# A change to a kernel

A Trainium2 kernel in raw Bass. Each change is traced through the code before it is run; then its result is given, and at the end why.

## The inputs

The reference program's inputs, by name, type and shape:

~~~text
L0_attn_x: float32 [8, 256, 128]
L0_attn_ln_g: float32 [128]
L0_attn_ln_b: float32 [128]
L0_attn_w1_w: float32 [128, 128]
L0_attn_w1_b: float32 [128]
L0_attn_v1_w: float32 [128, 128]
L0_attn_v1_b: float32 [128]
L0_attn_w2_w: float32 [128, 128]
L0_attn_w2_b: float32 [128]
L0_attn_conv_w: float32 [128, 1, 3]
L0_attn_A_log: float32 [128, 16]
L0_attn_D_skip: float32 [128]
L0_attn_W_dt: float32 [128, 128]
L0_attn_b_dt: float32 [128]
L0_attn_W_B: float32 [128, 16]
L0_attn_W_C: float32 [128, 16]
L0_ffn_Wqkv: float32 [6, 128, 3072]
L0_ffn_q_scale: float32 [6, 64]
L0_ffn_k_scale: float32 [6, 64]
L0_ffn_Wo: float32 [6, 1024, 128]
L0_ffn_ln_g: float32 [6, 128]
L0_ffn_ln_b: float32 [6, 128]
L0_ffn_W1: float32 [6, 128, 682]
L0_ffn_b1: float32 [6, 682]
L0_ffn_W2: float32 [6, 341, 128]
L0_ffn_b2: float32 [6, 128]
~~~

## The kernel

This version passes the check below. Parts that the changes do not touch are left out, as marked.

~~~python
from contextlib import ExitStack
import numpy as np
import concourse.bass as bass
from concourse import mybir
F32 = mybir.dt.float32
BF16 = mybir.dt.bfloat16
F32R = mybir.dt.float32r
ALU = mybir.AluOpType
ACT = mybir.ActivationFunctionType
AX = mybir.AxisListType
P = 128
BATCH, SEQ = 8, 256
HEADS, DH = 16, 64
PAIRS = HEADS // 2
WIN = 32
NWIN = SEQ // WIN
CHUNK_SEQS = 2
COLS = CHUNK_SEQS * SEQ
CHUNKS = BATCH // CHUNK_SEQS
# ... lines 20 to 26 left out
EPS = 1e-5
SUBSTEPS = PAIRS
RING = 11
POOL_BANKS = 7
SCORES_LAG = SUBSTEPS + 2
SCORES_REST_LAG = SCORES_LAG
SCALE_LAG = SCORES_LAG
OFF_LAG = SCORES_LAG + 1
EXP_LAG = SCORES_LAG + 2
TURN_LAG = SCORES_LAG + 3
VALUES_LAG = SCORES_LAG + 4
VALUES_REST_LAG = SCORES_LAG + 4
KEPT_LAG = SCORES_LAG + 4
V_LAG = 1
SPREAD_LAG = SCORES_LAG
PROBS = 2
GROUPS = HEADS // 4
W_V, W_COLS = 2 * P, 3 * P + WIN
ITEM_WINS = CHUNK_SEQS * NWIN
NORM_ROWS = 2 * GROUPS
C_IDENT, C_CENTER, C_MEAN, C_SUMSEL = 0, P, 2 * P, 2 * P + 1
C_TABLES = C_SUMSEL + 64
C_STAY = C_TABLES + 4 * SEQ
C_MASK = C_STAY
C_SPREAD = C_MASK + NWIN * 2 * WIN
C_END = C_SPREAD + GROUPS * (P + WIN)
V_QS, V_KS, V_G, V_B, V_B2, V_BA, V_BG, V_END = 0, 1, 2, 3, 4, 5, 8, 11
M_G, M_B, M_W1B, M_V1B, M_W2B, M_D, M_BDT, M_CONV, M_ALOG, M_END = 0, 1, 2, 3, 4, 5, 6, 7, 10, 26
def norm_row(p, which):
    return 32 * (2 * (p % 2) + which) + 2 * (p // 2)
class Waits:
    def __init__(self, engine):
        self.engine, self.passed = engine, {}
    def wait_ge(self, sem, value):
        if value > self.passed.get(sem, 0):
            self.passed[sem] = value
            self.engine.wait_ge(sem, value)
ITEMS = DEPTH * CHUNKS
# ... lines 65 to 71 stand in the diff
        n, p = divmod(t, SUBSTEPS)
        self.t, self.n, self.p = t, n, p
        self.now = (n, p) if n < ITEMS else None
        self.added = self.lagging(t, 1)
        self.scores = self.group(t, SCORES_LAG)
        self.scores_rest = self.group(t, SCORES_REST_LAG)
        self.values_rest = self.group(t, VALUES_REST_LAG)
        self.scale = self.group(t, SCALE_LAG)
        self.off = self.group(t, OFF_LAG)
        self.exps = self.group(t, EXP_LAG)
        self.turn = self.group(t, TURN_LAG)
        self.values = self.group(t, VALUES_LAG)
        self.kept = self.group(t, KEPT_LAG)
        self.v = self.lagging(t, V_LAG)
        self.norms = self.item(t, 8)
        self.norms_back = self.item(t, 9)
        self.couple = None
        if p % 2 == 0:
            m, couple = (n, p // 2 - 1) if p else (n - 1, PAIRS // 2 - 1)
            if 0 <= m < ITEMS and couple >= 0:
                self.couple = (m, couple)
        self.spread = self.group(t, SPREAD_LAG)
        self.out_first = next(((self.item(t, at), i) for i, at in ((0, 17),) if self.item(t, at) is not None), None)
        self.out_last = self.item(t, 21)
        self.center = self.item(t, 22)
        self.var = self.item(t, 23)
        self.root = self.item(t, 24)
        self.gates = self.item(t, 25)
        self.values_of = next(((self.item(t, at), js) for at, js in ((26, (0,)), (27, (1, 2))) if self.item(t, at) is not None), None)
        self.ffn_out = self.item(t, 28)
        self.load = (n // CHUNKS + 1, p) if self.now and n % CHUNKS == CHUNKS - 1 and n // CHUNKS + 1 < DEPTH else None
        behind = self.lagging(t, 2)
        self.load_split = None
        if behind and behind[0] % CHUNKS == CHUNKS - 1 and behind[0] // CHUNKS + 1 < DEPTH:
            self.load_split = (behind[0] // CHUNKS + 1, behind[1])
        self.first_split = p + 2 if n == 0 and p + 2 < PAIRS else None
        self.enter = (n + 1, p - 2) if n + 1 < CHUNKS and p in (2, 3, 4) else None
        self.split = n + 1 if n < ITEMS - 1 and p == SUBSTEPS - 2 else None
    def lagging(self, t, lag):
        n, p = divmod(t - lag, SUBSTEPS)
# ... lines 112 to 124 stand in the diff
    first = {SUBSTEPS * ITEMS: [("setup", 0, 0)]}
    for t in range(SUBSTEPS * ITEMS + 2, FIRST_STATE):
        for c in range(CHUNKS):
            due = 1 + (t - half_step(c)) * PREP_RATE[c][0] // PREP_RATE[c][1] if t >= half_step(c) else 0
            while prepare[c] and PREP_STAGES + 1 - len(prepare[c]) < due:
                first.setdefault(t, []).append(prepare[c].pop(0))
            while t >= half_step(c) and prepare[c] and prepare[c][0][2] in (1, 3, 8, 10, 15, 19, 20):
                first.setdefault(t, []).append(prepare[c].pop(0))
    first.setdefault(FIRST_STATE - 1, []).extend(prepare.pop(0))
    chains = {("prepare", c): prepare[c] for c in range(1, CHUNKS)}
# ... lines 135 to 141 stand in the diff
        room = SIDES_BESIDE
        for chain in sorted(chains, key=lambda chain: (chain[0] == "start", chain[0] == "prepare", chain[1])):
            if not room or not chains[chain] or s < begin.get(chain, 0):
                continue
            part = chains[chain][0]
            taken = BANK_READERS.get((part[0], part[2]), ())
            if not all(reader in done for reader in ring[-2:][:len(taken)]) and len(ring) >= 2:
                continue
            slots.setdefault(s, []).append(chains[chain].pop(0))
            done.add(part)
            ring += [(part[0], part[1], reader) for reader in taken]
            room -= 1
        for c in range(1, CHUNKS):
            assert s < STATES * c - 3 or not chains["prepare", c]
    assert not any(chains.values())
    last = [("added", CHUNKS - 1, s) for s in range(STATES - 3, STATES)] + [("finish", CHUNKS - 1, i) for i in range(FINISH_STAGES)]
    beside, behind = {}, {}
    for engine, late in SIDE_LATE.items():
        own = {t: list(parts) for t, parts in first.items()}
        rest = []
        for s in range(STATES * CHUNKS + late):
            at = own.setdefault(host[s], []) if s < len(host) else rest
            if s < STATES * CHUNKS:
                at.append(("state",) + divmod(s, STATES))
            at += slots.get(s - late, [])
        beside[engine], behind[engine] = own, rest + last
    second = {}
    for c in range(CHUNKS):
# ... lines 170 to 177 stand in the diff
SIDE_LATE = {"PE": 2, "DVE": 0, "ACT": 1, "POOL": 0}
BESIDE, SCAN_ORDER = parts_beside()
class Banks:
    def __init__(self):
        self.of, self.before, self.last, self.written, self.filled = {}, {}, {}, {}, {}
        self.around(2)
        for c in range(CHUNKS):
            self.use(("turn", c), "x_kept", c + 1)
        for k in range(STACKS):
            self.around(POOL_BANKS)
            self.stack(k)
            if k == 0:
                for what in SCAN_ORDER["PE"]:
                    self.part(what)
    def around(self, banks):
        self.banks, self.next, self.written = banks, 0, {}
    def use(self, key, sem, value):
        at = self.next
        self.next = (at + 1) % self.banks
        self.of[key], self.before[key], self.filled[key] = at, self.last.get(at), self.written.get(at, False)
        self.last[at] = (sem, value)
        self.written[at] = key[0] in ("proj", "v", "spread", "scores", "project", "ffn_out", "center", "var")\
            or key[0] in ("gate", "value") and HIDDEN_CUTS[key[3]][1] == P
    def index(self, key):
        return self.of[key]
    def free(self, key):
        return self.before[key]
    def norm(self, key):
        self.use(("center", key), "ln_kept", LN_ORDER[key] + 1)
    def var(self, key):
        self.use(("var", key), "ln_var_kept", LN_ORDER[key] + 1)
    def stack(self, k):
        if k == 0:
            self.norm(("enter", k, 0))
            self.var(("enter", k, 0))
        for st in PLAN:
            g = k * ITEMS
            if st.now:
                n, p = st.now
                self.use(("proj", k, n, p, 0), "cos_q", (g + n) * PAIRS + p + 1)
            if st.spread:
                n, group = st.spread
                self.use(("spread", k, n, group), "k_inv_kept", (g + n) * GROUPS + group + 1)
# ... lines 221 to 223 left out
            if st.scores:
                n, group = st.scores
                for seq in range(CHUNK_SEQS):
                    self.use(("scores", k, n, group, seq), "k_norms_off", ((g + n) * GROUPS + group) * 2 + seq + 1)
# ... lines 228 to 247 left out
            if st.values:
                n, group = st.values
                for j in range(4):
                    self.use(("att", k, n, group, j), "att_kept", ((g + n) * GROUPS + group) * 4 + j + 1)
# ... lines 252 to 258 left out
    def part(self, what):
# ... lines 260 to 273 left out
        elif kind == "prepare":
# ... lines 275 to 302 left out
v_projected v_kept norm_spread k_inv_kept mask_set scored k_norms_off row_max max_off q_norms_off exponent row_sum row_inv
probs_done probs_turned valued att_kept out_projected att_added gate_done gelu_done value_done hidden_done
# ... lines 305 to 312 left out
def macaron_kernel(nc, x_in, consts_in, vec_in, mvec_in, wqkv_in, wo_in, w1_in, w2_in,
                   mw_in, wb_in, out):
    ctx = ExitStack()
    with ctx:
        def sb(name, shape, dt=F32):
            return ctx.enter_context(nc.sbuf_tensor(name, shape, dt))
        def bank(name):
            return ctx.enter_context(nc.psum_tensor(name, [P, COLS], F32))
        S = {name: ctx.enter_context(nc.semaphore(name)) for name in SEMS}
# ... lines 322 to 330 left out
        xs = sb("xs", [P, 2, COLS])
# ... lines 332 to 334 left out
        xs_hi = sb("xs_hi", [P, 2, COLS], F32R)
        xs_lo = sb("xs_lo", [P, 2, COLS], F32R)
        spread_sel = sb("spread_sel", [P, GROUPS, P + WIN], F32R)
# ... lines 338 to 340 left out
        qk_ring = [sb("q_ring", [P, RING, COLS]), sb("k_ring", [P, RING, COLS])]
        v_buf = sb("v_buf", [P, 2, 2 * NWIN, 4 * DH])
        squares = sb("squares", [P, 4, COLS])
        layer_tables = sb("layer_tables", [P, 4, SEQ])
        sines = sb("sines", [P, 2, 2, COLS])
        partner = sb("partner", [P, 2, 2, COLS])
        norm_t = sb("norm_t", [P, ITEM_WINS, WIN])
        q_scale8 = sb("q_scale8", [P, 2, GROUPS, ITEM_WINS])
        k_inv = sb("k_inv", [P, WIN + COLS])
        inv_norm = k_inv[:, WIN:]
        inv_parts = sb("inv_parts", [P, COLS], F32R)
        att = sb("att", [P, PAIRS, COLS])
        row_max = sb("row_max", [P, 2, ITEM_WINS])
        row_sum = sb("row_sum", [P, 2, ITEM_WINS])
        probs = sb("probs", [P, PROBS, CHUNK_SEQS * COLS])
        probs_t = sb("probs_t", [P, 2, CHUNK_SEQS * COLS])
        centered = sb("centered", [P, COLS])
        rstd = sb("rstd", [P, COLS])
        var_t = norm_t
        hidden = sb("hidden", [P, len(HIDDEN_CUTS), COLS])
# ... lines 361 to 365 left out
        stage_v = qk_ring[0][:, 0:4, :].rearrange("p r (h d) -> p (r h) d", d=P)
        stage_out = v_buf[:, 0, 0:NWIN, :].rearrange("p w (h d) -> p (w h) d", d=P)
        first_raw = att[:, PAIRS // 2:, :].rearrange("p a (b c) -> p (a b) c", c=2 * P)
        first_raw_v = probs_t.rearrange("p i c -> p (i c)")[:, 0:PAIRS * (W_COLS - W_V)].rearrange("p (a c) -> p a c", a=PAIRS)
        out_tiles = out.rearrange("b (h p) d -> p (b h) d", p=P)
        raw_words = wqkv_raw.rearrange("p i c -> p (i c)")
        mw = raw_words[:, 0:4 * P].rearrange("p (m n) -> p m n", m=4)
        wbc = raw_words[:, 4 * P:5 * P]
        mvec = sb("mvec", [P, M_END])
        neg_a = sb("neg_a", [P, STATES])
        row_sel = sb("row_sel", [P, 2 * STATES], F32R)
        base = [sines[:, c // 2, c % 2, :] for c in range(CHUNKS)]
        padded = partner.rearrange("p i a c -> p (i a c)")[:, 0:CHUNK_SEQS * (SEQ + 2)].rearrange("p (s t) -> p s t", s=CHUNK_SEQS)
        v_tiles = [v_buf[:, i, 2 * j:2 * j + 2, :].rearrange("p w c -> p (w c)") for i in range(2) for j in range(NWIN)]
        tiles = [qk_ring[k][:, i, :] for i in range(RING) for k in (0, 1)] + v_tiles[NWIN:]
        prep_tiles = [[squares[:, j, :] for j in range(4)], v_tiles[0:4], [att[:, j, :] for j in range(4)]]
        m_xn, m_centered, m_square, m_turned = ([prep_tiles[c % 3][j] for c in range(CHUNKS)] for j in range(4))
        m_z, m_e, m_ln, m_corr = m_xn, m_centered, m_square, m_turned
        m_u, m_dt, m_dtu, m_gate = ([(v_tiles[4:8] + tiles)[4 * c + j] for c in range(CHUNKS)] for j in range(4))
        decay, hc, c_kept, hstate, m_y = tiles[12:16], tiles[16:20], tiles[20:23], tiles[23:26], v_tiles[0:2]
        bc = [wqkv_hi[:, 2:, :].rearrange("p a c -> p (a c)")[:, c * COLS:(c + 1) * COLS] for c in range(CHUNKS)]
        b_bank, c_bank, acc_bank = general[2:4], general[4:6], [general[6], sums]
        def mcol(i):
            return mvec[:, i:i + 1]
        def vcol(layer, i):
            return vec[:, layer * V_END + i:layer * V_END + i + 1]
        def chunk(c):
            return x[:, c * COLS:(c + 1) * COLS]
        def by_seq(a):
            return a.rearrange("p (s t) -> p s t", s=CHUNK_SEQS)
        def both(a):
            return a.unsqueeze(1).broadcast_to([P, CHUNK_SEQS, SEQ])
        def slot_of(n, p):
            return (n * PAIRS + p) % RING
        def cube(y):
            return y.rearrange("p (w k) -> p w k", k=2 * WIN)
        def spread_keys(y):
            return y.unsqueeze(2).broadcast_to([P, ITEM_WINS, 2 * WIN])
        def raw_loads(k, layer, p):
            return (k * (DEPTH - 1) + layer - 1) * len(range(p % 3, PAIRS, 3)) + p // 3 + 1
        def raw_of(p):
            return [(slice(0, W_COLS), wqkv_raw[:, p % 3, :])]
        def first_raw_of(p):
# ... lines 409 to 414 stand in the diff
        for k in range(STACKS):
            count += 1
            SHIFTED["enter", k, 0] = count
            for st in PLAN:
                for key in (("att", k, st.out_last), ("ffn", k, st.ffn_out), ("enter", k, st.enter[0] if st.enter and st.enter[1] == 2 else None)):
                    if key[2] is not None and key[2] not in (range(ITEMS - CHUNKS, ITEMS) if key[0] == "ffn" else ()):
                        count += 1
                        SHIFTED[key] = count
        def shifted_for(k, n):
            return SHIFTED["enter", k, n] if n < CHUNKS else SHIFTED["ffn", k, n - CHUNKS]
        def sync_program(e):
            w = Waits(e)
            e.dma_start(consts[:, :], consts_in[:, 0:C_STAY]).then_inc(S["consts_loaded"], 16)
            e.dma_start(recast[:, 0:C_END - C_STAY], consts_in[:, C_STAY:]).then_inc(S["recast_loaded"], 16)
            e.dma_start(vec[:, :], vec_in).then_inc(S["vec_loaded"], 16)
            e.dma_start(stage_v, x_in.rearrange("b (h p) d -> p (b h) d", p=P)).then_inc(S["x_loaded"], 16)
            sync_stack(e, w, 0)
            sync_stack(e, w, 1)
            for c in range(CHUNKS):
                w.wait_ge(S["out_kept"], c + 1)
                e.dma_start(out_tiles[:, 4 * c:4 * c + 4, :], stage_out[:, 4 * c:4 * c + 4, :]).then_inc(S["out_stored"], 16)
            w.wait_ge(S["out_stored"], 16 * CHUNKS)
        def sync_stack(e, w, k):
            if k == 0:
                store_bases(e, w, k)
            if k == 0:
                w.wait_ge(S["bf16_consts"], 1)
            w.wait_ge(S["out_projected"], k * ITEMS * 2)
            e.dma_start(first_raw, wqkv_in[0][:, :, 0:W_V]).then_inc(S["first_loaded"], 16)
            e.dma_start(first_raw_v, wqkv_in[0][:, :, W_V:]).then_inc(S["first_loaded"], 16)
            load_wo(e, w, k, 0)
            load_w1(e, w, k, 0)
            load_w2(e, w, k, 0)
            if k:
                store_bases(e, w, k)
                meet(w)
            for st in PLAN:
                if st.now:
# ... lines 453 to 468 left out
            for c in range(CHUNKS):
# ... lines 470 to 472 left out
                e.dma_start(base[c], base_dram[:, c * COLS:(c + 1) * COLS]).then_inc(S[f"base{c}_loaded"], 16)
        def store_bases(e, w, k):
            for c in range(CHUNKS):
# ... lines 476 to 479 left out
                e.dma_start(base_dram[:, c * COLS:(c + 1) * COLS], chunk(c)).then_inc(S[f"base{c}_stored"], 16)
# ... lines 481 to 549 left out
        def pe_out(e, w, k, n, i):
# ... lines 551 to 553 left out
            w.wait_ge(S["att_kept"], (m * GROUPS + OUT_PAIRS[i][-1] // 2 + 1) * 4)
# ... lines 555 to 557 left out
        def pe_values(e, w, k, n, group, blocks):
            m = k * ITEMS + n
            i = m * GROUPS + group
            w.wait_ge(S["probs_turned"], i + 1)
# ... lines 562 to 566 left out
            for kb in blocks:
                width = 2 * WIN if kb < NWIN - 1 else WIN
                for seq in range(CHUNK_SEQS):
                    for q in range(4):
                        h = head_at(q, seq)
                        lhs = v_buf[32 * q:32 * q + 32, n % 2, seq * NWIN + kb, group * DH:(group + 1) * DH]
                        at = seq * COLS + kb * 64 + WIN
                        rhs = probs_t[32 * q:32 * q + 32, i % 2, at:at + width]
                        o = g[2 * seq + h // 2][DH * (h % 2):DH * (h % 2) + DH, kb * WIN:kb * WIN + width]
# ... lines 576 to 578 left out
        def pe_scores(e, w, k, n, group, windows):
# ... lines 580 to 583 left out
            g = [general_of(("scores", k, n, group, seq)) for seq in range(CHUNK_SEQS)]
            if windows[0] == 0:
                for seq in range(CHUNK_SEQS):
                    key = ("scores", k, n, group, seq)
                    if BANKS.filled[key]:
                        w.wait_ge(S["mask_set"], MASKED[key])
                    else:
                        pe_bank(w, key)
                        e.matmul(g[seq][:, :], ident_bf[:, :], mask_bf[:, :], start=True, stop=False, skip_group_check=True)
            for win in windows:
                for seq in range(CHUNK_SEQS):
                    for q in range(4):
                        h = head_at(q, seq)
                        slot, r0 = slot_of(n, 2 * group + h // 2), DH * (h % 2)
                        t0, back = seq * SEQ + win * WIN, WIN if win else 0
                        qw = qk_ring[0][r0:r0 + DH, slot, t0:t0 + WIN]
                        kw = qk_ring[1][r0:r0 + DH, slot, t0 - back:t0 + WIN]
                        o = g[seq][32 * q:32 * q + 32, win * 2 * WIN + WIN - back:(win + 1) * 2 * WIN]
                        done = e.matmul(o, qw, kw, start=False, stop=True, skip_group_check=True)
            if windows[-1] == NWIN - 1:
                done.then_inc(S["scored"], 1)
# ... lines 605 to 613 left out
        def pe_spread(e, w, k, n, group):
            g = pe_bank(w, ("spread", k, n, group))
            w.wait_ge(S["inv_parts"], k * ITEMS + n + 1)
            for seq in range(CHUNK_SEQS):
                sel, cut = spread_sel[:, group, seq * WIN:seq * WIN + P], slice(seq * SEQ, (seq + 1) * SEQ)
                done = e.matmul(g[:, cut], sel, inv_parts[:, cut], start=seq == 0, stop=True, skip_group_check=True)
            done.then_inc(S["norm_spread"], 1)
        def pe_v(e, w, k, n, p):
# ... lines 622 to 625 left out
            for seq in range(CHUNK_SEQS):
                cut, cols = slice(seq * SEQ, (seq + 1) * SEQ), slice(W_V + seq * WIN, W_V + seq * WIN + P)
                e.matmul(g[:, cut], wqkv_lo[:, p, cols], xs_hi[:, r, cut], start=seq == 0, stop=False, skip_group_check=True)
# ... lines 629 to 692 left out
        def vector_program(e):
# ... lines 694 to 696 left out
            e.tensor_copy(spread_sel[:, :, :], recast[:, C_SPREAD - C_MASK:C_END - C_STAY].rearrange("p (g c) -> p g c", g=GROUPS))
            w.wait_ge(S["consts_loaded"], 16)
            e.tensor_copy(ident_bf[:, :], ident).then_inc(S["bf16_consts"], 1)
            e.tensor_tensor(row_sel[:, :], ident[:, 0:2 * STATES], ident[:, 2 * STATES:4 * STATES], ALU.add).then_inc(S["m_sel"], 1)
# ... lines 701 to 708 left out
        def dve_var(e, w, key):
# ... lines 710 to 715 left out
            e.tensor_scalar(var_t[:, :, 0:1], var_t[:, :, 0:1], EPS, None, ALU.add).then_inc(S["ln_var_turned"], 1)
# ... lines 717 to 732 left out
        def dve_rotate(e, w, k, n, p, which):
# ... lines 734 to 743 left out
            if held >= 0:
                w.wait_ge(S["scored"], (k * ITEMS + held // PAIRS) * GROUPS + held % PAIRS // 2 + 1)
            e.tensor_tensor(by_seq(qk_ring[which][:, slot_of(n, p), :]), g, both(layer_tables[:, 2 * which, :]), ALU.mult).then_inc(S[f"cos_{side}"], 1)
# ... lines 747 to 752 left out
        def dve_v(e, w, k, n, p):
            m, half = k * ITEMS + n, p % 2
            w.wait_ge(S["v_projected"], m * PAIRS + p + 1)
            if n >= 2:
                w.wait_ge(S["valued"], (m - 2) * GROUPS + p // 2 + 1)
            at = p // 2 * DH + half * WIN
            e.transpose(v_buf[:, n % 2, :, at:at + WIN], general_of(("v", k, n, p)).rearrange("p (w c) -> p w c", c=WIN))\
                .then_inc(S["v_kept"], 1)
        def dve_split_tokens(e, w, k, n):
            m = k * ITEMS + n
            w.wait_ge(S["xs_hi"], m + 1)
            e.tensor_tensor(xs_lo[:, n % 2, :], xs[:, 1, :], xs_hi[:, n % 2, :].bitcast(F32), ALU.subtract).then_inc(S["xs_lo"], 1)
        def dve_out(e, w, k, n, i):
            m, c = k * ITEMS + n, n % CHUNKS
            w.wait_ge(S["out_projected"], m * 2 + i + 1)
            w.wait_ge(S["shifted"], shifted_for(k, n))
            w.wait_ge(S["att_added"], m * 2 + i)
            e.tensor_tensor(chunk(c), chunk(c), general_of(("project", k, n, i))[:, :], ALU.add).then_inc(S["att_added"], 1)
        def dve_norms(e, w, k, n):
            m = k * ITEMS + n
            w.wait_ge(S["squares_summed"], (m + 1) * (PAIRS // 2))
            w.wait_ge(S["k_norms_turned"], m)
            w.wait_ge(S["ln_rstd_turned"], turned["roots"])
            e.transpose(norm_t.rearrange("p w h -> p (w h)"), sums[:, :]).then_inc(S["sums_kept"], 1)
            w.wait_ge(S["sums_kept"], m + 1)
            e.tensor_scalar(norm_t[:, :, 0:NORM_ROWS], norm_t[:, :, 0:NORM_ROWS], 1e-24, None, ALU.max).then_inc(S["sums_turned"], 1)
            w.wait_ge(S["sums_turned"], m + 1)
            e.reciprocal(norm_t[:, :, 0:NORM_ROWS], norm_t[:, :, 0:NORM_ROWS]).then_inc(S["sums_inverted"], 1)
        def dve_norms_back(e, w, k, n):
            m = k * ITEMS + n
            w.wait_ge(S["k_root"], m + 1)
            root, low, high = (norm_t[:, :, i * NORM_ROWS:(i + 1) * NORM_ROWS] for i in range(3))
            e.tensor_copy(high.bitcast(F32R), root).then_inc(S["norms_high"], 1)
            w.wait_ge(S["norms_high"], m + 1)
            e.tensor_tensor(low, root, high, ALU.subtract).then_inc(S["norms_low"], 1)
            w.wait_ge(S["norms_low"], m + 1)
            w.wait_ge(S["k_norms_off"], 2 * m * GROUPS)
            e.transpose(inv_norm, norm_t.rearrange("p w h -> p (w h)")).then_inc(S["k_norms_turned"], 1)
            turned["norms"] = m + 1
# ... lines 792 to 815 stand in the diff
            e.reciprocal(row_sum[:, i % 2, :], row_sum[:, i % 2, :]).then_inc(S["row_inv"], 1)
        def dve_turn(e, w, k, n, group):
            i = (k * ITEMS + n) * GROUPS + group
            w.wait_ge(S["probs_done"], i + 1)
# ... lines 820 to 826 stand in the diff
            w.wait_ge(S["value_done"], i + 1)
            w.wait_ge(S["gelu_done"], i + 1)
            e.scalar_tensor_tensor(out=hidden[0:m, j, :], in0=general_of(("value", k, n, j))[0:m, :],
                                   scalar=vcol(n // CHUNKS, V_BA + j)[0:m, :], in1=hidden[0:m, j, :],
                                   op0=ALU.add, op1=ALU.mult).then_inc(S["hidden_done"], 1)
        def dve_ffn_add(e, w, k, n):
            w.wait_ge(S["ffn_done"], k * ITEMS + n + 1)
            w.wait_ge(S["shifted"], SHIFTED["att", k, n])
            e.scalar_tensor_tensor(out=chunk(n % CHUNKS), in0=general_of(("ffn_out", k, n))[:, :], scalar=vcol(n // CHUNKS, V_B2),
                                   in1=chunk(n % CHUNKS), op0=ALU.add, op1=ALU.add).then_inc(S["ffn_added"], 1)
        def dve_first_splits(e, w, k):
            for p in range(2):
                dve_split_pair(e, w, k, 0, p, first_raw_of(p))
            dve_split_tokens(e, w, k, 0)
        def vector_stack(e, w, k):
            if k == 0:
                for stage in (1, 2):
                    dve_enter(e, w, k, 0, stage)
                dve_first_splits(e, w, k)
            for st in PLAN:
                if st.now:
                    dve_rotate(e, w, k, *st.now, 0)
                if st.scale:
                    dve_scores(e, w, k, *st.scale)
                if st.var is not None:
                    dve_var(e, w, ("ffn", k, st.var))
                if st.out_last is not None:
                    dve_out(e, w, k, st.out_last, 1)
                if st.values_of:
                    for j in st.values_of[1]:
                        dve_hidden(e, w, k, st.values_of[0], j)
                if st.norms_back is not None:
                    dve_norms_back(e, w, k, st.norms_back)
                if st.first_split is not None:
                    dve_split_pair(e, w, k, 0, st.first_split, first_raw_of(st.first_split))
                if st.split is not None:
                    dve_split_tokens(e, w, k, st.split)
                if st.ffn_out is not None:
                    dve_ffn_add(e, w, k, st.ffn_out)
# ... lines 866 to 940 left out
        def act_norms(e, w, k, n):
            m = k * ITEMS + n
            w.wait_ge(S["sums_inverted"], m + 1)
            if n >= 2:
                w.wait_ge(S["q_norms_off"], (m - 1) * GROUPS)
            for q in range(4):
                for seq in range(CHUNK_SEQS):
                    head, wins = head_at(q, seq), slice(seq * NWIN, (seq + 1) * NWIN)
                    h, r0 = head % 2, 2 * WIN * (head // 2)
                    src = norm_t[r0:r0 + WIN, wins, h:NORM_ROWS:2].rearrange("p w g -> p g w")
                    e.activation(q_scale8[WIN * q:WIN * q + WIN, n % 2, :, wins], src, ACT.Sqrt, scale=QK_SCALE * QK_SCALE)\
                        .then_inc(S["q_scaled"], 1)
            w.wait_ge(S["q_scaled"], (m + 1) * 8)
            e.activation(norm_t[:, :, 0:NORM_ROWS], norm_t[:, :, 0:NORM_ROWS], ACT.Sqrt).then_inc(S["k_root"], 1)
        def act_norms_high(e, w, k, n):
            m = k * ITEMS + n
            w.wait_ge(S["k_norms_turned"], m + 1)
            w.wait_ge(S["norm_spread"], m * GROUPS)
            e.activation(inv_parts[:, :], inv_norm, ACT.Copy).then_inc(S["inv_parts"], 1)
        def act_gelus(e, w, k, n):
            w.wait_ge(S["ffn_done"], k * ITEMS + n)
            for j, (a, m) in enumerate(HIDDEN_CUTS):
                w.wait_ge(S["gate_done"], (k * ITEMS + n) * 3 + j + 1)
                e.activation(hidden[0:m, j, :], general_of(("gate", k, n, j))[0:m, :], ACT.Gelu, bias=vcol(n // CHUNKS, V_BG + j)[0:m, :])\
                    .then_inc(S["gelu_done"], 1)
        def act_mask(e, w, k, n, group):
            for seq in range(CHUNK_SEQS):
                key = ("scores", k, n, group, seq)
                if BANKS.filled[key]:
                    w.wait_ge(S["bf16_consts"], 1)
                    w.wait_ge(S[BANKS.free(key)[0]], BANKS.free(key)[1])
                    e.activation(general_of(key)[:, :], mask_bf[:, :], ACT.Copy).then_inc(S["mask_set"], 1)
        def act_k_inv(e, w, k, n, group):
            i = (k * ITEMS + n) * GROUPS + group
            w.wait_ge(S["norm_spread"], i + 1)
            w.wait_ge(S["k_norms_off"], 2 * i)
            e.activation(k_inv[:, WIN:], general_of(("spread", k, n, group))[:, :], ACT.Copy).then_inc(S["k_inv_kept"], 1)
        def act_att(e, w, k, n, group):
            w.wait_ge(S["valued"], (k * ITEMS + n) * GROUPS + group + 1)
            w.wait_ge(S["out_projected"], (k * ITEMS + n - 1) * 2 + (1, 1, 2, 2)[group] if k + n else 0)
            if k == 0 and n == 0:
                w.wait_ge(S["bf16_consts"], 1)
            if n == 0 and group >= 2:
                w.wait_ge(S["wqkv_lo"], (k * DEPTH + 1) * PAIRS)
            for j in range(4):
                seq, pair = j // 2, 2 * group + j % 2
                e.activation(att[:, pair, seq * SEQ:(seq + 1) * SEQ], general_of(("att", k, n, group, j))[:, 0:SEQ], ACT.Copy)\
# ... lines 988 to 994 stand in the diff
            w.wait_ge(S["first_loaded"], 32 * (k + 1))
            for p in range(2):
                act_split_pair(e, w, k, 0, p, first_raw_of(p))
            act_split_tokens(e, w, k, 0)
        def scalar_stack(e, w, k):
            if k == 0:
                act_enter(e, w, k, 0, 0)
                act_enter(e, w, k, 0, 2)
                act_first_splits(e, w, k)
            for st in PLAN:
                if st.scores:
                    act_mask(e, w, k, *st.scores)
                if st.now:
                    act_square(e, w, k, *st.now, 0)
                if st.root is not None:
                    act_root(e, w, ("ffn", k, st.root))
                if st.spread:
                    act_k_inv(e, w, k, *st.spread)
                if st.norms_back is not None:
                    act_norms(e, w, k, st.norms_back)
                if st.split is not None:
                    act_split_tokens(e, w, k, st.split)
                if st.gates is not None:
                    act_gelus(e, w, k, st.gates)
                if st.center is not None:
                    act_center(e, w, ("ffn", k, st.center))
                if st.now:
                    act_square(e, w, k, *st.now, 1)
                if st.load_split:
                    layer, p = st.load_split
                    w.wait_ge(S[f"raw{p % 3}_loaded"], 16 * raw_loads(k, layer, p))
                    act_split_pair(e, w, k, layer, p, raw_of(p))
                if st.exps:
                    act_exp(e, w, k, *st.exps)
                if st.kept:
                    act_att(e, w, k, *st.kept)
                if st.first_split is not None:
                    act_split_pair(e, w, k, 0, st.first_split, first_raw_of(st.first_split))
# ... lines 1033 to 1042 left out
                if st.ffn_out is not None and st.ffn_out < ITEMS - CHUNKS:
                    n = st.ffn_out
                    w.wait_ge(S["ffn_added"], k * ITEMS + n + 1)
                    w.wait_ge(S["xs_lo"], k * ITEMS + n + CHUNKS)
                    act_shift(e, w, n % CHUNKS, 1)
                for what in BESIDE[k]["ACT"].get(st.t, ()):
                    scalar_part(e, w, *what)
        def gpsimd_program(e):
            w = Waits(e)
            e.memset(k_inv[:, 0:WIN], 1.0).then_inc(S["ones_set"], 1)
            e.memset(xs[:, :, :], 0.0).then_inc(S["shift_zeroed"], 1)
            gpsimd_stack(e, w, 0)
            gpsimd_scan(e, w)
            e.drain().then_inc(S["end_pool"], 1)
            meet(w)
            gpsimd_stack(e, w, 1)
        def pool_square(e, w, key):
            i = LN_ORDER[key]
            w.wait_ge(S["ln_kept"], i + 1)
            w.wait_ge(S["ln_scaled"], i)
            e.tensor_tensor(rstd[:, :], centered[:, :], centered[:, :], ALU.mult).then_inc(S["ln_squared"], 1)
        def pool_scale(e, w, key, dst):
            w.wait_ge(S["ln_rstd_turned"], LN_ORDER[key] + 1)
            e.tensor_tensor(dst, centered[:, :], rstd[:, :], ALU.mult).then_inc(S["ln_scaled"], 1)
        def pool_affine(e, w, key, dst, gain, bias):
            w.wait_ge(S["ln_scaled"], LN_ORDER[key] + 1)
            e.tensor_scalar(dst, centered[:, :], gain, bias, ALU.mult, ALU.add).then_inc(S["ln_affine"], 1)
        def pool_enter(e, w, k, c, stage):
            if stage == 0:
                pool_square(e, w, ("enter", k, c))
            elif stage == 2:
                w.wait_ge(S[f"base{c}_stored"], 16 * (k + 1))
                pool_scale(e, w, ("enter", k, c), chunk(c))
        def pool_rotate(e, w, k, n, p, which):
            i, side = (k * ITEMS + n) * PAIRS + p, SIDE[which]
            y = qk_ring[which][:, slot_of(n, p), :]
            w.wait_ge(S[f"moved{i % 2}"], (i // 2 + 1) * 64)
            w.wait_ge(S[f"cos_{side}"], i + 1)
# ... lines 1081 to 1099 stand in the diff
            w.wait_ge(S["wqkv_hi"], (k * DEPTH + layer) * PAIRS + p + 1)
            for cut, part in raw_of(p):
                e.tensor_tensor(wqkv_lo[:, p, cut], part, wqkv_hi[:, p, cut].bitcast(F32), ALU.subtract).then_inc(S["wqkv_lo"], 1)
        def gpsimd_stack(e, w, k):
            if k == 0:
                pool_enter(e, w, k, 0, 0)
                pool_enter(e, w, k, 0, 2)
            for st in PLAN:
                if st.off:
                    pool_sub(e, w, k, *st.off)
                if st.root is not None:
                    key = ("ffn", k, st.root)
                    pool_scale(e, w, key, centered[:, :])
                    layer = st.root // CHUNKS
                    w.wait_ge(S["vec_loaded"], 16)
                    pool_affine(e, w, key, centered[:, :], vcol(layer, V_G), vcol(layer, V_B))
                if st.off:
                    pool_scores(e, w, k, *st.off)
                if st.center is not None:
                    pool_square(e, w, ("ffn", k, st.center))
                if st.load_split:
                    pool_split_pair(e, w, k, *st.load_split)
                if st.added:
                    pool_rotate(e, w, k, *st.added, 0)
                if st.exps:
                    pool_probs(e, w, k, *st.exps)
                if st.enter:
                    pool_enter(e, w, k, *st.enter)
                if st.added:
                    pool_rotate(e, w, k, *st.added, 1)
                for what in BESIDE[k]["POOL"].get(st.t, ()):
                    gpsimd_part(e, w, *what)
        def scan_tiles_free(w):
            w.wait_ge(S["scored"], ITEMS * GROUPS)
            w.wait_ge(S["valued"], ITEMS * GROUPS)
        def chunk_tiles_free(w, c):
            if c == 0:
                w.wait_ge(S["valued"], (ITEMS - 1) * GROUPS)
            else:
                w.wait_ge(S["scored"], ITEMS * GROUPS)
        def tensor_part(e, w, kind, c, i):
# ... lines 1141 to 1172 left out
            elif kind == "prepare":
# ... lines 1174 to 1212 left out
        def vector_part(e, w, kind, c, i):
            r = c % 2
            if kind == "state":
# ... lines 1216 to 1223 left out
                e.tensor_tensor_scan(hstate[at % 3], decay[at % 4], b_bank[at % 2][:, :], 0.0, ALU.mult, ALU.add).then_inc(S["m_scan"], 1)
            elif kind == "finish":
                if i == 0:
# ... lines 1227 to 1229 left out
                    e.scalar_tensor_tensor(out=m_y[r], in0=m_u[c], scalar=mcol(M_D), in1=acc_bank[r][:, :], op0=ALU.mult, op1=ALU.add)\
                        .then_inc(S["m_skip"], 1)
                elif i == 2:
                    w.wait_ge(S["m_last"], c + 1)
                    e.scalar_tensor_tensor(out=chunk(c), in0=general_of(("m_last", c))[:, :], scalar=mcol(M_W2B), in1=chunk(c),
                                           op0=ALU.add, op1=ALU.add).then_inc(S["m_done"], 1)
# ... lines 1236 to 1242 left out
            elif kind == "half":
                w.wait_ge(S[f"base{i}_loaded"], 16 * (c + 1))
                w.wait_ge(S["ffn_added"], c * ITEMS + ITEMS - CHUNKS + i + 1)
                e.scalar_tensor_tensor(out=chunk(i), in0=chunk(i), scalar=0.5, in1=base[i], op0=ALU.mult, op1=ALU.add)\
                    .then_inc(S["half_added"], 1)
            elif kind == "out":
                w.wait_ge(S["out_turned"], i + 1)
                w.wait_ge(S["valued"], (2 * ITEMS - 1) * GROUPS)
                e.tensor_copy(stage_out[:, 4 * i:4 * i + 4, :], general_of(("out", i)).rearrange("p (h d) -> p h d", d=P))\
                    .then_inc(S["out_kept"], 1)
            elif kind == "prepare":
                dve_prepare(e, w, c, i)
        def dve_prepare(e, w, c, i):
            j = i // 7
            if i in (1, 8):
                w.wait_ge(S[f"m_centered{j}"], c + 1)
                if i == 1:
                    if c == 0:
                        w.wait_ge(S["squares_summed"], ITEMS * (PAIRS // 2))
                    elif c == 1:
                        w.wait_ge(S["valued"], (ITEMS - 1) * GROUPS)
# ... lines 1264 to 1269 left out
            elif i in (3, 10):
                w.wait_ge(S[f"m_var{j}"], c + 1)
                e.tensor_scalar(m_square[c], general_of(("m_var", c, j))[:, :], EPS, None, ALU.add).then_inc(S[f"m_var_kept{j}"], 1)
# ... lines 1273 to 1281 left out
            elif i == 15:
# ... lines 1283 to 1285 left out
                e.tensor_scalar(padded[:, :, 1:SEQ + 1], by_seq(general_of(("m_x1", c))[:, :]), mcol(M_W1B), None, ALU.add)\
                    .then_inc(S["m_padded"], 1)
            elif i == 16:
# ... lines 1289 to 1293 left out
                e.scalar_tensor_tensor(out=u3, in0=padded[:, :, 1:SEQ + 1], scalar=mcol(M_CONV + 1), in1=u3, op0=ALU.mult, op1=ALU.add)\
                    .then_inc(S["m_conv1"], 1)
                w.wait_ge(S["m_conv1"], c + 1)
                e.scalar_tensor_tensor(out=u3, in0=padded[:, :, 2:SEQ + 2], scalar=mcol(M_CONV + 2), in1=u3, op0=ALU.mult, op1=ALU.add)\
                    .then_inc(S["m_conv"], 1)
            elif i == 19:
                w.wait_ge(S["m_dt"], c + 1)
                e.tensor_scalar(m_z[c], general_of(("m_dt", c))[:, :], mcol(M_BDT), None, ALU.add).then_inc(S["m_z"], 1)
# ... lines 1302 to 1307 left out
            elif i == 21:
                w.wait_ge(S["m_exp"], c + 1)
                e.tensor_scalar(m_corr[c], m_e[c], 1.0, None, ALU.add).then_inc(S["m_corr"], 1)
            elif i == 23:
# ... lines 1312 to 1317 left out
                e.scalar_tensor_tensor(out=m_dt[c], in0=m_z[c], scalar=0.0, in1=m_ln[c], op0=ALU.max, op1=ALU.add).then_inc(S["m_step"], 1)
# ... lines 1319 to 1327 left out
        def scalar_part(e, w, kind, c, i):
# ... lines 1329 to 1356 left out
            elif kind == "prepare":
# ... lines 1358 to 1382 left out
        def gpsimd_part(e, w, kind, c, i):
# ... lines 1384 to 1408 left out
            elif kind == "prepare":
# ... lines 1410 to 1415 left out
                elif i == 13:
# ... lines 1417 to 1419 left out
                    e.tensor_scalar(m_xn[c], m_centered[c], mcol(M_G), mcol(M_B), ALU.mult, ALU.add).then_inc(S["m_affine"], 1)
# ... lines 1421 to 1442 left out
def constants():
# ... lines 1444 to 1468 left out
    for group in range(GROUPS):
# ... lines 1470 to 1474 left out
def kernel(**inputs):
# ... lines 1476 to 1489 left out
    wv = wv.reshape(DEPTH, P, GROUPS, 4, 2, WIN).transpose(0, 1, 2, 4, 3, 5).reshape(DEPTH, P, PAIRS, P)
# ... lines 1491 to 1503 left out
~~~

## The check

Each version is built for the chip and then run in the instruction-level simulator with its race detector on. The run must end, and the outputs must be finite and agree with the reference within bounds. A version can fail by a data race, a semaphore race, a deadlock, NaN or inf, wrong values, a read of memory that it has not written, or a refusal by the build. The simulator fills memory that was never written with NaN and refuses most reads of bytes that still belong to an earlier tile. The race detector takes semaphore waits and drains, with what follows from them, as order. Queue order serves between TensorE's matmuls and transposes, except in the row-tile case below; on another engine it does not order a compute instruction's write after an earlier compute instruction's read, whatever the distance. It also counts as data races, when nothing orders them, two engines on one PSUM bank and 32-partition quadrant, reads included; two matmuls from different row tiles of one tiling mode into one bank and quadrant; and two Pool instructions in which different Q7 cores both read or both write the same 16 partitions, the cores being counted from each operand's start partition. A wait on an engine's compute instruction covers its earlier compute instructions. Most reads of SBUF or PSUM bytes last written under another tensor's name are refused, padding included.

## Change 1, to the kernel above

~~~diff
--- before.py
+++ after.py
@@ -65,7 +65,8 @@
 STACKS = 2
 STEPS = SUBSTEPS * (ITEMS + 3) + 7
 OUT_PAIRS = ((0, 1, 2, 3), (4, 5, 6, 7))
-LAST_STEP = SUBSTEPS * (ITEMS - 1) + 28
+DRAIN = 3
+LAST_STEP = SUBSTEPS * (ITEMS - 1) + 28 - DRAIN
 PREP_STAGES, FINISH_STAGES, START_STAGES = 24, 3, 8
 class Step:
     def __init__(self, t):
@@ -112,13 +113,17 @@
         return (n, p) if 0 <= n < ITEMS else None
     def group(self, t, lag):
         n, p = divmod(t - lag, SUBSTEPS)
+        if n == ITEMS - 1:
+            return (n, p) if p < GROUPS else None
         return (n, p // 2) if p % 2 == 0 and 0 <= n < ITEMS else None
     def item(self, t, lag):
+        if lag > 17 and t >= SUBSTEPS * (ITEMS - 1) + lag - DRAIN:
+            return ITEMS - 1 if t == SUBSTEPS * (ITEMS - 1) + lag - DRAIN else None
         n, p = divmod(t - lag, SUBSTEPS)
         return n if p == 0 and 0 <= n < ITEMS else None
 PLAN = [Step(t) for t in range(STEPS)]
 def half_step(c):
-    return max(SUBSTEPS * ITEMS + 2, SUBSTEPS * (ITEMS - CHUNKS + c) + 29)
+    return max(SUBSTEPS * ITEMS + 2, SUBSTEPS * (ITEMS - CHUNKS + c) + 29 - (DRAIN if c == CHUNKS - 1 else 0))
 def parts_beside():
     prepare = {c: [("half", 0, c)] + [("prepare", c, i) for i in range(PREP_STAGES)] for c in range(CHUNKS)}
     host = [t for t in range(FIRST_STATE, LAST_STEP + 1) for _ in range(STATES_BESIDE)]
@@ -135,7 +140,7 @@
     chains.update({("finish", c): [("finish", c, i) for i in range(FINISH_STAGES)] for c in range(CHUNKS - 1)})
     chains["start", 0] = [("start", 0, i) for i in range(START_STAGES)]
     begin = {("finish", c): STATES * (c + 1) + 4 for c in range(CHUNKS - 1)}
-    begin["prepare", CHUNKS - 1] = len(host)
+    begin.update({("prepare", c): STATES_BESIDE * max(0, half_step(c) - FIRST_STATE) for c in range(1, CHUNKS)})
     begin["start", 0] = STATES * (CHUNKS - 1)
     slots, done, ring = {}, set(), []
     for s in range(STATES * CHUNKS):
@@ -170,8 +175,8 @@
         second.setdefault(half_step(c), []).append(("half", 1, c))
         second.setdefault(min(half_step(c) + 2, STEPS - 1), []).append(("out", 1, c))
     return (beside, {engine: second for engine in SIDE_LATE}), behind
-PREP_RATE = ((2, 1), (4, 3), (4, 3), (4, 3))
-FIRST_STATE, STATES_BESIDE = SUBSTEPS * ITEMS + 15, 3
+PREP_RATE = ((5, 2), (5, 2), (4, 3), (4, 3))
+FIRST_STATE, STATES_BESIDE = SUBSTEPS * ITEMS + 12, 3
 SIDES_BESIDE = 2
 BANK_READERS = {("prepare", 0): (1,), ("prepare", 2): (3,), ("prepare", 7): (8,), ("prepare", 9): (10,), ("prepare", 14): (15, 15),
                 ("prepare", 18): (19, 20), ("finish", 1): (2,), ("start", 0): (1,), ("start", 2): (3,)}
@@ -409,6 +414,11 @@
             return [(slice(0, W_V), first_raw[:, p, :]), (slice(W_V, W_COLS), first_raw_v[:, p, :])]
         def head_at(q, seq):
             return (q + seq) % 4
+        def probs_of(n, group):
+            if n == ITEMS - 1 and group in (1, 2):
+                slot = slot_of(n - 1, 5)
+                return qk_ring[group - 1][:, slot:slot + 2, :].rearrange("p r c -> p (r c)")
+            return probs[:, group % PROBS, :]
         def general_of(key):
             return general[BANKS.index(key)]
         SHIFTED, count = {}, 0
@@ -792,24 +802,29 @@
         def dve_scores(e, w, k, n, group):
             i = (k * ITEMS + n) * GROUPS + group
             w.wait_ge(S["scored"], i + 1)
-            w.wait_ge(S["probs_turned"], i - PROBS + 1)
+            if n == ITEMS - 1 and group in (1, 2):
+                w.wait_ge(S["scored"], (k * ITEMS + n) * GROUPS)
+            elif n == ITEMS - 1:
+                w.wait_ge(S["probs_turned"], (k * ITEMS + n) * GROUPS - (group == 0))
+            else:
+                w.wait_ge(S["probs_turned"], i - PROBS + 1)
             w.wait_ge(S["k_inv_kept"], i + 1)
             w.wait_ge(S["ones_set"], 1)
             for seq in range(CHUNK_SEQS):
                 start = k_inv[:, seq * SEQ:seq * SEQ + 1]
                 keys = bass.AP(start.tensor, start.offset, [list(start.ap[0]), [WIN, NWIN], [1, 2 * WIN]])
-                y = probs[:, i % PROBS, seq * COLS:(seq + 1) * COLS]
+                y = probs_of(n, group)[:, seq * COLS:(seq + 1) * COLS]
                 e.tensor_tensor(cube(y), cube(general_of(("scores", k, n, group, seq))[:, :]), keys, ALU.mult).then_inc(S["k_norms_off"], 1)
         def dve_max(e, w, k, n, group):
             i = (k * ITEMS + n) * GROUPS + group
             w.wait_ge(S["k_norms_off"], 2 * i + 2)
             w.wait_ge(S["max_off"], i - 1)
-            e.tensor_reduce(row_max[:, i % 2, :], cube(probs[:, i % PROBS, :]), AX.X, ALU.max).then_inc(S["row_max"], 1)
+            e.tensor_reduce(row_max[:, i % 2, :], cube(probs_of(n, group)), AX.X, ALU.max).then_inc(S["row_max"], 1)
         def dve_sums(e, w, k, n, group):
             i = (k * ITEMS + n) * GROUPS + group
             w.wait_ge(S["exponent"], i + 1)
             w.wait_ge(S["probs_done"], i - 1)
-            e.tensor_reduce(row_sum[:, i % 2, :], cube(probs[:, i % PROBS, :]), AX.X, ALU.add).then_inc(S["row_sum"], 1)
+            e.tensor_reduce(row_sum[:, i % 2, :], cube(probs_of(n, group)), AX.X, ALU.add).then_inc(S["row_sum"], 1)
         def dve_sum_inv(e, w, k, n, group):
             i = (k * ITEMS + n) * GROUPS + group
             w.wait_ge(S["row_sum"], i + 1)
@@ -820,7 +835,7 @@
             if n == 0:
                 w.wait_ge(S["wqkv_lo"], (k * DEPTH + 1) * PAIRS)
             w.wait_ge(S["valued"], i - 1)
-            e.transpose(probs_t[:, i % 2, :], probs[:, i % PROBS, :]).then_inc(S["probs_turned"], 1)
+            e.transpose(probs_t[:, i % 2, :], probs_of(n, group)).then_inc(S["probs_turned"], 1)
         def dve_hidden(e, w, k, n, j):
             a, m = HIDDEN_CUTS[j]
             i = (k * ITEMS + n) * 3 + j
@@ -988,7 +1003,7 @@
                     .then_inc(S["att_kept"], 1)
         def act_exp(e, w, k, n, group):
             i = (k * ITEMS + n) * GROUPS + group
-            y = probs[:, i % PROBS, :]
+            y = probs_of(n, group)
             w.wait_ge(S["q_norms_off"], i + 1)
             e.activation(y, y, ACT.Exp).then_inc(S["exponent"], 1)
         def act_first_splits(e, w, k):
@@ -1081,19 +1096,19 @@
             e.tensor_tensor(y, y, partner[:, i % 2, which, :], ALU.add).then_inc(S[f"rotated_{side}"], 1)
         def pool_sub(e, w, k, n, group):
             i = (k * ITEMS + n) * GROUPS + group
-            y = cube(probs[:, i % PROBS, :])
+            y = cube(probs_of(n, group))
             w.wait_ge(S["row_max"], i + 1)
             e.tensor_tensor(y, y, spread_keys(row_max[:, i % 2, :]), ALU.subtract).then_inc(S["max_off"], 1)
         def pool_scores(e, w, k, n, group):
             m = k * ITEMS + n
             i = m * GROUPS + group
-            y = cube(probs[:, i % PROBS, :])
+            y = cube(probs_of(n, group))
             w.wait_ge(S["max_off"], i + 1)
             w.wait_ge(S["q_scaled"], (m + 1) * 8)
             e.tensor_tensor(y, y, spread_keys(q_scale8[:, n % 2, group, :]), ALU.mult).then_inc(S["q_norms_off"], 1)
         def pool_probs(e, w, k, n, group):
             i = (k * ITEMS + n) * GROUPS + group
-            y = cube(probs[:, i % PROBS, :])
+            y = cube(probs_of(n, group))
             w.wait_ge(S["row_inv"], i + 1)
             e.tensor_tensor(y, y, spread_keys(row_sum[:, i % 2, :]), ALU.mult).then_inc(S["probs_done"], 1)
         def pool_split_pair(e, w, k, layer, p):
~~~

### Trace

1. Hunks in order.
- `DRAIN = 3` and `LAST_STEP` three lower.
- `group`: the last item's groups run one step apart. `item`: lags above 17 come three steps early for the last item. `half_step(3)` is three lower.
- `begin` is set for every prepare chain. `PREP_RATE` rises for chunks 0 and 1. `FIRST_STATE` goes from +15 to +12.
- `probs_of`: groups 1 and 2 of the last item use two slots of `q_ring` and `k_ring`.
- `dve_scores` waits are redone. Max, sums, turn, exp, sub, scores and probs go through `probs_of`.

Below, I is ITEMS and "+x" is step 8(I-1)+x.

2. Shape of `probs_of`. `slot_of(n - 1, 5)` is (8(I-2)+5) mod 11. `DEPTH` is in left-out lines. DEPTH 2 gives I=8, 53 mod 11 = 9, so slots 9 and 10, and `slot + 2` = 11 is in range. DEPTH 3 gives 8 and DEPTH 4 gives 7. DEPTH 1 would give 10 and overrun, but the `load` logic for later layers makes sense only above 1. Two slots of 512 make 1024 contiguous fp32, which equals `CHUNK_SEQS * COLS`. Engines and memory stay the same (SBUF), all from partition 0.

3. Are those slots live? The last item's pairs are indices 56 to 63, slots 1 to 8. Slots 9 and 10 held pairs 5 and 6 of item 6, read by its groups 2 and 3. The DVE waits `scored` for 4m, and already for i+1, which covers both. The partner moves precede `moved`, then `rotated`, then `scored`. Square reads, wherever they read, come before `squares_summed`, which `dve_norms` of item 6 waited on. The first write is therefore ordered.

4. Who takes the slots afterwards? `tiles[18..21]` are `hc[2:4]` and `c_kept[0:2]`. `scan_tiles_free` waits `scored` and `valued` for all groups, and `valued` follows `probs_turned`. Chunks 1 to 3 have `chunk_tiles_free` with only `scored`, which would not cover a probability read. Their tiles are `tiles[0..11]`, slots 0 to 5, not 9 or 10 (nor 7 or 8 for DEPTH 3 or 4). This closes by index. The callers are left out. Names stay `q_ring` and `k_ring`, so no foreign-name read arises.

5. `probs` itself. Last group 0 uses slot 0, last held by item I-2 group 2. The wait is 4m-1, which counts that group (index 4m-2). Group 3 uses slot 1, last held by I-2 group 3. The wait 4m counts it, and its turn is at +11 while group 3 scores run at +13. Stack 1 group 0 waits `probs_turned` for i-1 and group 1 for i; both cover the old reads.

6. Other double buffers at one group per step. `row_max` waits `max_off` i-1, `row_sum` waits `probs_done` i-1, and `probs_t` waits `valued` i-1. `k_inv` waits `k_norms_off` 2i. All are by count, not by distance.

7. Does the dense order cycle? Scores run at +10..+13, off +11..+14, exp +12..+15, turn +13..+16, values and kept +14..+17. Turn of group 2 at +15 needs group 0 valued at +14. ACT `act_att` group 2 at +16 needs I-2's second out projection at +13. Out first at +17 needs groups 0 and 1 kept by +15; out last at +18 needs group 3 kept at +17. Rotation ended at +8, before group 3 scores. No printed wait points forward.

8. The `item` clamp. I-2's step for any lag is five below the clamp start, so it is not lost, and the last item appears once. `SHIFTED` keeps its order: att I-2 at +13, att I-1 at +18.

9. Schedule asserts, with STATES = 26-10 = 16. `host` is +20..+25, six steps, 18 entries. Chunk 1 starts at 8I+5 with due 1, 3, 6, 8, 11, 13, 16; reader pulls leave 16..23. At s=0..7 they drain, and part 18 at s=2 meets an empty ring. The limit 13 holds.

10. Chunk 2 begins at s=3: half at 3, part 0 at 4, part 14 at 18. `finish` 0 enters at 20, 21 and 22. Part 18 at s=22 is checked against chunk 3's reader 1, not yet done, so it slips to 23. Then 19 to 23 run at s=24..28. The assert bites at s=29, when the chain is empty. It closes with one slot spare.

11. Chunk 3 begins at s=18: part 0 at 19, 1 at 22, 2 refused at 23 and taken at 24, 7 at 29, 14 at 36, 15 at 37, 18 at 40, 23 at 45. The assert first tests s=45 after the slot is filled. It closes with none spare. The start chain from 48 and `finish` 2 from 52 fit in 64.

12. Preparation against live data. Chunk 0 reaches part 15 near 8I+8, while its `v_buf` half needs I-2 valued, at 8I+4. Chunk 1 starts at 8I+5 and its `valued` wait is for the same count. Half 2 is at 8I+13, after `ffn_added` of I-2 at 8I+12. Half 3 falls in the tail after the last FFN add at 8I+17.

13. New overlap: last item's center at +19 meets I-2's values j=1,2 at +19, and its var at +20 meets I-2's `ffn_out`. `centered` is single. Does `act_center` wait for the value matmuls? Those lines are left out, as is the TensorE order. A wait on `value_done` would be met at +19; a wait on `ffn_done` with var ahead of `ffn_out` could cycle. This stays open.

14. Banks. Preparation parts aside, step +17 holds four att, one project and three gates, eight uses of seven banks. ACT runs `act_gelus` before `act_att`, so gates reusing an att bank of the same step would cycle; gates ahead of att would not. The allocation order is left out. The free counts come from `BANKS`, recomputed from `PLAN`, so a race is unlikely, but a stall is not excluded.

15. Weighing. Every printed place closes: ring slots by step 3, asserts by steps 10 and 11. The riskiest new access is the DVE write of scores into `q_ring`/`k_ring`, closed by `w.wait_ge(S["scored"], ...)` and later by `scan_tiles_free`. The remaining doubt is a deadlock from steps 13 and 14, in unseen order. The forecast is a pass.

Verdict before the run: it passes the check (chance of passing: 69 in 100).

### Result

The version passed the check.

## Why change 1 passed

A near version deadlocked:

~~~text
DeadlockException: Deadlock detected!
simulate(): machine quiescent with 53 timeline(s) still parked — deadlock:
  core 0 I-1723: parked on SemWait { wait: SyncWait { sync_type: semaphore, id: 172, ant_name: Some("out_projected"), wait_mode: sem_ge_imm, wait_value: Some(48), wait_reg: None }, receive_overhead_ns: 0 }
  core 0 I-20806: parked on SemWait { wait: SyncWait { sync_type: semaphore, id: 159, ant_name: Some("mask_set"), wait_mode: sem_ge_imm, wait_value: Some(187), wait_reg: None }, receive_overhead_ns: 29 }
[cut]
~~~

From that version to this one:

~~~diff
--- before.py
+++ after.py
@@ -416,7 +416,7 @@
             return (q + seq) % 4
         def probs_of(n, group):
-            if n == ITEMS - 1 and group >= PROBS:
+            if n == ITEMS - 1 and group in (1, 2):
                 slot = slot_of(n - 1, 5)
-                return qk_ring[group - PROBS][:, slot:slot + 2, :].rearrange("p r c -> p (r c)")
+                return qk_ring[group - 1][:, slot:slot + 2, :].rearrange("p r c -> p (r c)")
             return probs[:, group % PROBS, :]
         def general_of(key):
@@ -803,6 +803,8 @@
             i = (k * ITEMS + n) * GROUPS + group
             w.wait_ge(S["scored"], i + 1)
-            if n == ITEMS - 1 and group >= PROBS:
+            if n == ITEMS - 1 and group in (1, 2):
                 w.wait_ge(S["scored"], (k * ITEMS + n) * GROUPS)
+            elif n == ITEMS - 1:
+                w.wait_ge(S["probs_turned"], (k * ITEMS + n) * GROUPS - (group == 0))
             else:
                 w.wait_ge(S["probs_turned"], i - PROBS + 1)
~~~

The easiest place to break is the last item's probability buffers, now that `group` issues its groups one step apart. Count steps from 8(ITEMS-1). The previous item's group 3 turns at +11. The last item's groups score at +10 to +13. `vector_stack` issues `dve_scores` early in a step, and `dve_turn` only in the left-out part behind it.

The near version kept group 1, at +11, in `probs`. Its wait `i - PROBS + 1` equals 4m, the very turn queued behind it on the same engine. DVE could never pass.

Here group 1 uses the ring and, for that buffer's reuse, waits only for `scored` 4m. Group 3 returns to `probs` at +13 and waits for turn count 4m, issued at +11. Group 0, at +10, waits for 4m-1, issued at +9. The deciding rule comes from the code: a wait must not need a later instruction of its own in-order queue.

The printed part of the message does not name the DVE wait. `out_projected` 48 likely is `k * ITEMS * 2` before stack 1, giving ITEMS 24. `mask_set` 187 likely is PE behind an ACT mask whose bank waits on the missing `k_norms_off`.

The borrowed slots are then 5 and 6, outside the last item's 8, 9, 10, 0 to 4. A chip run of this version was not run.

The trace in hindsight. The forecast was right. Step 5 decided it with "its turn is at +11 while group 3 scores run at +13", though it never says why group 1 had to leave `probs`.

Loose in step 5: "group 1 for i" holds only if i is group 0's index; in group 1's own i the wait is i-1. That is the same count, and it covers the last group 3.

Steps 2 to 4 guessed DEPTH. With the likely ITEMS 24, "Slots 9 and 10" are 5 and 6. "indices 56 to 63, slots 1 to 8" are 184 to 191 in slots 8, 9, 10, 0 to 4. "`tiles[18..21]`" are `tiles[10..13]`: `m_dtu[3]`, `m_gate[3]`, `decay[0:2]`. So "closes by index" fails for chunk 3; the `ffn_added` wait of its half part orders it.

The run settles the stalls left open in steps 13 and 14, which rested on left-out lines.

To carry over. When groups of one item are packed closer in a software pipeline, compare, for each buffer reuse wait, the step and the place within the step of the awaited instruction with those of the waiter on the same engine.
